# A change to a kernel

A Trainium2 kernel in raw Bass. Each change is traced through the code before it is run; then its result is given, and at the end why.

## The inputs

From the reference program:

~~~python
kernel_name = 'mk_seq_preln_d1_jaxref_r8_45c972'
~~~

The reference program's inputs, by name, type and shape:

~~~text
L0_attn_x: float32 [32, 256, 128]
L0_attn_Wq: float32 [4, 128, 128]
L0_attn_bq: float32 [4, 128]
L0_attn_Wk: float32 [4, 128, 128]
L0_attn_bk: float32 [4, 128]
L0_attn_Wv: float32 [4, 128, 128]
L0_attn_bv: float32 [4, 128]
L0_attn_Wo: float32 [4, 128, 128]
L0_attn_bo: float32 [4, 128]
L0_attn_u_bias: float32 [4, 16, 8]
L0_attn_W1: float32 [4, 512, 128]
L0_attn_b1: float32 [4, 512]
L0_attn_W2: float32 [4, 128, 512]
L0_attn_b2: float32 [4, 128]
L0_attn_ln1_w: float32 [4, 128]
L0_attn_ln1_b: float32 [4, 128]
L0_attn_ln2_w: float32 [4, 128]
L0_attn_ln2_b: float32 [4, 128]
L0_ffn_router_w: float32 [16, 128]
L0_ffn_correction_bias: float32 [16]
L0_ffn_gate_w: float32 [16, 128, 32]
L0_ffn_up_w: float32 [16, 128, 32]
L0_ffn_down_w: float32 [16, 32, 128]
L0_ffn_shared_gate_w: float32 [256, 128]
L0_ffn_shared_up_w: float32 [256, 128]
L0_ffn_shared_down_w: float32 [128, 256]
~~~

## The kernel

This version passes the check below. Parts that the changes do not touch are left out, as marked.

~~~python
from contextlib import ExitStack
from dataclasses import dataclass
import numpy as np
import concourse.bass as bass
from concourse import mybir
F32 = mybir.dt.float32
F32R = mybir.dt.float32r
BF16 = mybir.dt.bfloat16
ALU = mybir.AluOpType
ACT = mybir.ActivationFunctionType
AX_X = mybir.AxisListType.X
B, S, D = 32, 256, 128
H, HD = 16, 8
LAYERS, DI = 4, 512
T = S // 128
N = LAYERS * B
# ... lines 17 to 21 left out
ROWS = 64
# ... lines 23 to 25 left out
MROW = ROWS - 2
# ... lines 27 to 35 left out
LEAD, LAG = 1, 6
# ... lines 37 to 39 left out
V_BANK, F1_BANK, QK_BANK, PV_BANK, DOWN_BANK = 1, 5, 7, 1, 6
UP_BANK = (0, 6)
ROWS_BANK, PROJ_BANK, XN2_BANK = 0, 3, 7
X_STARTS = (0, 2, 4, 8, 12, 16, 20, 24, 28)
E, G, EH = 16, 4, 32
# ... lines 45 to 50 stand in the diff
EXP_SET, GELU_SET = "natural_log_exp_and_others", "gelu_and_others"
def wait_alone(eng, sem, value, apart):
    if not isinstance(value, int):
        eng.wait_ge(sem, value)
        eng.sem_inc(apart, 1)
    elif value > 0:
        eng.wait_ge(sem, value)
def bank_left(eng, *uses):
    for lives, sem, value in uses:
        if lives:
            eng.wait_ge(sem, value)
            return
def at_least(eng, sem, value):
    if not isinstance(value, int) or value > 0:
        eng.wait_ge(sem, value)
def capped(value, most):
    return min(value, most) if isinstance(value, int) else value
# ... lines 68 to 76 left out
def product_of_parts(pe, out, w, x):
    pe.matmul(out, w[0], x[0], start=True, stop=False)
    pe.matmul(out, w[1], x[0], start=False, stop=False)
    return pe.matmul(out, w[0], x[1], start=False, stop=True)
def position_tables():
# ... lines 82 to 87 left out
    turn = np.stack([np.broadcast_to(s8[None][per], whole).reshape(128, S),
                     np.broadcast_to(c8[None][per], whole).reshape(128, S)], axis=1).astype(np.float32)
    parts = f32r_parts(np.ascontiguousarray(np.concatenate([cos, sin], axis=1).T))
    keys = np.zeros((TILES, HD, LANE, S), np.float32)
    for c, p in enumerate(PARTS_K):
# ... lines 93 to 95 left out
    half, row, col = np.arange(64), np.arange(64)[:, None], np.arange(128)[None, :]
# ... lines 97 to 109 left out
    eye = np.eye(128, dtype=np.float32)
    return {"c_turn": turn.reshape(128, -1), "c_keys": keys, "c_eye": eye, "c_halves": halves}
# ... lines 112 to 130 left out
def early_parts(nc, ctx):
    def sb(name, shape, dt=F32):
        return ctx.enter_context(nc.sbuf_tensor(name, shape, dt))
    def sem(name):
        return ctx.enter_context(nc.semaphore(name))
    return Early(
# ... lines 137 to 139 left out
        rstd=sb("erstd", [128, GT]), xn=sb("exn", [128, GT, D]),
        landed=sem("early_landed"), second_landed=sem("second_landed"),
        x1_ready=sem("x1_ready"), stats_done=sem("estats_done"), mv_ready=sem("emv_ready"),
        ve_ready=sem("eve_ready"), rstd_ready=sem("erstd_ready"), xn_ready=sem("exn_ready"))
def layers_program(nc, a, h_all, ex):
    with ExitStack() as ctx:
        def sb(name, shape, dt=F32):
            return ctx.enter_context(nc.sbuf_tensor(name, shape, dt))
        def sem(name):
            return ctx.enter_context(nc.semaphore(name))
        bank = ctx.enter_context(nc.psum_tensor("bank", [128, 8, 512], F32))
# ... lines 151 to 165 left out
        eye = eye_t[:]
# ... lines 167 to 169 left out
        expo = sb("expo", [128, 16])
# ... lines 171 to 220 left out
        apart_dve, apart_pool = (sem(f"apart_{e}") for e in ("dve", "pool"))
# ... lines 222 to 278 left out
        down_done = sem("down_done")
# ... lines 280 to 284 left out
        SLOTS = range(-LEAD, N + LAG)
        def layer(n):
            return n // B
        def live(n):
            return 0 <= n < N
# ... lines 290 to 293 left out
        def _(sp):
            def rows_of_x(c):
                lo, hi = X_STARTS[c], (X_STARTS + (B,))[c + 1]
                sp.dma_start(h_all[:, lo:hi], x_tiles[:, lo:hi]).then_inc(x_landed[c], 16)
# ... lines 298 to 301 left out
            sp.dma_start(eye, a["c_eye"]).then_inc(first_landed, 16)
# ... lines 303 to 329 left out
            def experts_early():
                sp.dma_start(ex.w_in[:], a["w_in"]).then_inc(ex.landed, 16)
                sp.dma_start(ex.w_router[:], a["router"]).then_inc(ex.landed, 16)
                sp.dma_start(ex.bias_rows[:], a["correction"].rearrange("(o e) -> o e", o=1).broadcast_to([128, E])
                             ).then_inc(ex.landed, 16)
                sp.dma_start(ex.eye[:], a["c_eye"]).then_inc(ex.landed, 16)
# ... lines 336 to 399 left out
        def _(pe):
# ... lines 401 to 406 left out
            def f2(n):
# ... lines 408 to 415 left out
                product_of_parts(pe, bank[:, QK_BANK, S:2 * S], w(1), x).then_inc(qk_done, 1)
# ... lines 417 to 423 left out
            def m_mask(k, half):
                heads = 4 if k < 2 else 2
                for b in range(TILES):
                    rows = slice(b * ROWS, (b + 1) * ROWS)
# ... lines 428 to 431 left out
            def m_masks(n, k):
                if k == 0:
                    bank_left(pe, (live(n), max_done[4], n + 1))
                    bank_left(pe, (live(n - 3), h1_ready, n - 2), (live(n), max_done[4], n + 1))
                elif k == 1:
                    bank_left(pe, (live(n - 5), h2_ready, n - 4))
                    bank_left(pe, (live(n - 4), xn2T_ready, n - 3), (live(n + 1), cosines_used, n + 2))
                elif k == 2:
                    bank_left(pe, (live(n - 2), exp_done[0], n - 1))
                    bank_left(pe, (live(n + 2), xn1T_ready, n + 3), (live(n - 2), exp_done[0], n - 1))
                elif k == 3:
                    bank_left(pe, (live(n), max_done[2], n + 1))
                elif k == 4:
                    bank_left(pe, (live(n - 2), exp_done[4], n - 1))
                elif k == 5:
                    bank_left(pe, (live(n - 5), gelu_done, FC * (n - 5) + 2))
                    bank_left(pe, (live(n - 3), context_out, n - 2), (live(n + 1), v_ready, n + 2))
                m_mask(k, 0)
                if k >= 2:
                    m_mask(k, 1)
            def m_scores(n, k):
                r, b0 = n % RING, M_BANK[k]
                if k == M_FIRST:
                    pe.wait_ge(stack_landed[r], 16 * STACK_DMAS * (n // RING + 1))
                    pe.wait_ge(rot_landed[r], 16 * NP * (n // RING + 1))
                t, heads = (0, 4) if k < 2 else (1, 2)
                p0, wide = heads * (k - 2 * t), 512 // heads
                for i in range(heads):
                    if heads == 4 and i == 1:
                        m_mask(k, 1)
                    for b in range(TILES):
                        rows = slice(b * ROWS, b * ROWS + MROW)
                        last = pe.matmul(bank[:, b0 + b, i * wide:(i + 1) * wide],
                                         qstack[rows, r, p0 + i, t * 128:(t + 1) * 128],
                                         kstack[rows, r, p0 + i, 0:wide], start=False, stop=True,
                                         skip_group_check=True)
                last.then_inc(scores_done[k], 1)
# ... lines 469 to 475 left out
            def a_mask(k, half):
                heads = 2 if k % 3 < 2 else 4
                for b in range(TILES):
                    rows = slice(b * ROWS, (b + 1) * ROWS)
# ... lines 480 to 502 left out
            def a_scores(n, k):
# ... lines 504 to 506 left out
                half, kind = k // 3, k % 3
                heads, q0, kt = (2, 0, 0) if kind < 2 else (4, 128, 1)
                p0, wide = 4 * half + (2 * kind if kind < 2 else 0), 512 // heads
                for i in range(heads):
                    if heads == 4 and i == 1:
                        a_mask(k, 1)
                    for b in range(TILES):
                        rows = slice(b * ROWS, (b + 1) * ROWS)
# ... lines 515 to 558 left out
            def up(n, part):
# ... lines 560 to 565 left out
                for c in (2 * part, 2 * part + 1):
                    last = product_of_parts(pe, bank[:, UP_BANK[part], (c % 2) * S:(c % 2 + 1) * S],
# ... lines 568 to 570 left out
            def down(n, t):
                if t == 0:
                    pe.wait_ge(gelu_done, FC * (n + 1))
                    if n == 0:
                        pe.wait_ge(later_landed, 16 * LATER_DMAS)
                    if n == B:
                        pe.wait_ge(w_rest_landed, 16 * REST_DMAS)
                    bank_left(pe, (live(n + 3), exp_done[5], n + 4), (live(n), gelu_done, FC * (n + 1)))
                for c in range(FC):
                    last = pe.matmul(bank[:, DOWN_BANK, t * 128:(t + 1) * 128], hidden[:, c, t * 128:(t + 1) * 128],
                                     w_2[:, layer(n), c], start=(c == 0), stop=(c == FC - 1))
                if t == 1:
                    last.then_inc(down_done, 1)
            pe.wait_ge(first_landed, 32)
            for s in SLOTS:
# ... lines 586 to 589 left out
                if live(s - 2):
                    m_masks(s - 2, 2)
                if live(s - 4):
                    a_scores(s - 4, 1)
                if live(s - 2):
                    m_scores(s - 2, 2)
# ... lines 596 to 599 left out
                if live(s - 2):
                    m_masks(s - 2, 1)
                if live(s - 2):
                    m_scores(s - 2, 1)
# ... lines 604 to 607 left out
                if live(s - 2):
                    m_masks(s - 2, 3)
                if live(s - 2):
                    m_scores(s - 2, 3)
                if live(s - 2):
                    m_masks(s - 2, 4)
                if live(s - 2):
                    m_scores(s - 2, 4)
# ... lines 616 to 622 left out
                    up(s - 6, 0)
                if live(s - 5):
                    b3(s - 5)
                if live(s - 4):
# ... lines 627 to 640 stand in the diff
                    a_masks(s - 3, 0)
                if live(s - 1):
                    m_scores(s - 1, 5)
                if live(s - 3):
# ... lines 645 to 649 left out
                if live(s - 6):
                    down(s - 6, 0)
# ... lines 652 to 657 left out
                if live(s - 6):
                    down(s - 6, 1)
        @block.scalar
        def _(act):
# ... lines 662 to 677 left out
            def split_first(n):
# ... lines 679 to 681 left out
                for src in range(2):
                    last = act.activation(base[:, n % 2, 0, src], bank[:, QK_BANK, src * S:(src + 1) * S], ACT.Identity,
                                          bias=b_cols[:, layer(n), src:src + 1])
                last.then_inc(qk_first, 1)
            def context_copy(n):
# ... lines 687 to 690 left out
                act.copy(ctxT_raw[:].rearrange("p g c -> p (g c)"), bank[:, PV_BANK, :]).then_inc(context_out, 1)
# ... lines 692 to 696 left out
            def gelu(n):
                if n == 0:
                    act.wait_ge(later_landed, 16 * LATER_DMAS)
                for c in range(FC):
                    act.wait_ge(up_done[c // 2], n + 1)
                    if c == 0:
                        at_least(act, down_done, n)
                    act.activation(hidden[:, c], bank[:, UP_BANK[c // 2], (c % 2) * S:(c % 2 + 1) * S], ACT.Gelu,
                                   bias=b_1[:, layer(n), c:c + 1]).then_inc(gelu_done, 1)
            def place_keys(r):
                act.copy(kstack[:, r], keys_f.unsqueeze(1).broadcast_to([128, PLACES, S])).then_inc(keys_placed, 1)
# ... lines 708 to 748 left out
        def _(dve):
            dve.memset(expo[:], -0.5).then_inc(expo_filled, 1)
# ... lines 751 to 763 left out
            def norm_stats(stats, mv, stats_sem, mv_sem, n):
# ... lines 765 to 771 left out
            def norm_apply(xn, mv, rstd, rstd_sem, used_sem, xn_sem, n):
                dve.wait_ge(rstd_sem, n + 1)
                at_least(dve, used_sem, n)
                for t in range(T):
                    dve.tensor_scalar(xn[:, t], h_all[:, n % B, t], mv[:, t, 0:1], rstd[:, t:t + 1],
                                      ALU.subtract, ALU.mult).then_inc(xn_sem, 1)
# ... lines 778 to 789 left out
            def turn_cosines(n):
                dve.wait_ge(qk_first, n + 1)
                at_least(dve, turn_landed, 64 * n)
                dve.scalar_tensor_tensor(turn_c[:], bank[:, QK_BANK, 0:S], b_cols[:, layer(n), 2:3], turn[:, 1],
                                         ALU.add, ALU.mult).then_inc(cosines_used, 1)
            def turn_sines(n):
                dve.wait_ge(qk_first, n + 1)
                at_least(dve, rot_ready, n)
                dve.scalar_tensor_tensor(turn_s[:], bank[:, QK_BANK, 0:S], b_cols[:, layer(n), 2:3], turn[:, 0],
                                         ALU.add, ALU.mult).then_inc(sines_used, 1)
# ... lines 800 to 833 left out
            def resid_1(n):
# ... lines 835 to 837 left out
                dve.tensor_tensor(h, bank[:, PROJ_BANK, 0:S], h, ALU.add).then_inc(h1_ready, 1)
            def experts_stats():
# ... lines 840 to 842 left out
                dve.tensor_tensor(h, w_1[:].rearrange("p (c d) -> p c d", c=GT), h, ALU.add).then_inc(ex.x1_ready, 1)
                dve.wait_ge(ex.x1_ready, 1)
                for t in range(GT):
                    last = dve.bn_stats(ex.stats[:, t], h_all[:, t // 2, t % 2])
                last.then_inc(ex.stats_done, 1)
                dve.wait_ge(ex.stats_done, 1)
                for t in range(GT):
                    last = dve.bn_aggr(ex.mv[:, t], ex.stats[:, t])
                last.then_inc(ex.mv_ready, 1)
            def experts_stats_second():
# ... lines 853 to 855 left out
                dve.tensor_tensor(h, turn[:].rearrange("p b (t d) -> p (b t) d", t=T), h, ALU.add).then_inc(ex.x1_ready, 1)
                dve.wait_ge(ex.x1_ready, 2)
                for t in range(GT):
                    last = dve.bn_stats(ex.stats[:, t], h_all[:, 2 + t // 2, t % 2])
                last.then_inc(ex.stats_done, 1)
                dve.wait_ge(ex.stats_done, 2)
                dve.wait_ge(ex.xn_ready, 1)
                for t in range(GT):
                    last = dve.bn_aggr(ex.mv[:, t], ex.stats[:, t])
                last.then_inc(ex.mv_ready, 1)
            def experts_norm():
                dve.wait_ge(ex.rstd_ready, 1)
# ... lines 868 to 870 left out
                last.then_inc(ex.xn_ready, 1)
            def resid_2(n):
                h = h_all[:, n % B].rearrange("p t c -> p (t c)")
                dve.wait_ge(b2_added, n + 1)
                dve.wait_ge(down_done, n + 1)
                dve.tensor_tensor(h, bank[:, DOWN_BANK, 0:S], h, ALU.add).then_inc(h2_ready, 1)
            for s in SLOTS:
# ... lines 878 to 901 left out
                if s == -1:
# ... lines 903 to 907 left out
                    dve.tensor_tensor(b_cols[:, :, 2:3], b_cols[:, :, 2:3], u_cols[:], ALU.add).then_inc(consts_cast, 1)
# ... lines 909 to 931 left out
        def _(pool):
            def power_in(n):
# ... lines 934 to 939 left out
                pool.tensor_tensor(rstd1[:], ve1[:], expo[:, 0:2 * T], ALU.pow).then_inc(rstd1_ready, 1)
            def power(ve, mv, rstd, mv_sem, ve_sem, rstd_sem, n):
                pool.wait_ge(mv_sem, n + 1)
                pool.tensor_scalar(ve[:, 0:T], mv[:, :, 1], EPS_LAYER, None, ALU.add).then_inc(ve_sem, 1)
                pool.wait_ge(ve_sem, n + 1)
                pool.tensor_tensor(rstd[:, 0:T], ve[:, 0:T], expo[:, 0:T], ALU.pow).then_inc(rstd_sem, 1)
            def split_qkv(ly):
# ... lines 947 to 952 left out
                pool.tensor_tensor(w_now[:, ly % 2, 1], w, high.bitcast(F32), ALU.subtract).then_inc(weights_now, 1)
# ... lines 954 to 976 left out
            def turned(n):
# ... lines 978 to 980 left out
                pool.tensor_tensor(turn_x[:], turn_s[:], turn_x[:], ALU.add).then_inc(rot_ready, 1)
# ... lines 982 to 996 left out
            def normalize_context(n):
                pool.wait_ge(inv_ready, n + 1)
                pool.wait_ge(num_landed, 32 * (n + 1))
                pool.tensor_tensor(ctx_num[:], ctx_num[:], ctx_den[:], ALU.mult).then_inc(ctxT_ready, 1)
            def add_row(n, rows, landed, dmas, read_sem, value, added_sem):
# ... lines 1002 to 1006 left out
                h = h_all[:, n % B]
                pool.tensor_tensor(h, h, rows[:, layer(n)].unsqueeze(1).broadcast_to([128, T, D]), ALU.add
# ... lines 1009 to 1023 left out
            for s in SLOTS:
# ... lines 1025 to 1034 left out
                if s in (N + 4, N + 5):
                    g = s - N - 3
                    pool.wait_ge(ex.mv_ready, g)
                    pool.tensor_scalar(ex.ve[:], ex.mv[:, :, 1], 1e-5, None, ALU.add).then_inc(ex.ve_ready, 1)
                    pool.wait_ge(ex.ve_ready, g)
                    at_least(pool, ex.xn_ready, g - 1)
                    pool.tensor_tensor(ex.rstd[:], ex.ve[:], expo[:, 0:GT], ALU.pow).then_inc(ex.rstd_ready, 1)
                if live(s + 1) and 0 < s + 1 < B:
                    power_in(s + 1)
                if live(s + 1) and s + 1 >= B:
                    power(ve1, mv1, rstd1, mv1_ready, ve1_ready, rstd1_ready, s + 1)
# ... lines 1046 to 1049 left out
                if live(s - 5):
                    power(ve2, mv2, rstd2, mv2_ready, ve2_ready, rstd2_ready, s - 5)
# ... lines 1052 to 1059 left out
def experts_program(nc, a, h_all, out, ex):
    with ExitStack() as ctx:
        def sb(name, shape, dt=F32):
            return ctx.enter_context(nc.sbuf_tensor(name, shape, dt))
        def sem(name):
            return ctx.enter_context(nc.semaphore(name))
        bank = ctx.enter_context(nc.psum_tensor("ebank", [128, 8, 512], F32))
        NG = NT // GT
        w_in, w_router, bias_rows = ex.w_in, ex.w_router, ex.bias_rows
        eye, stats, mv, ve, rstd, xn = ex.eye, ex.stats, ex.mv, ex.ve, ex.rstd, ex.xn
# ... lines 1070 to 1076 stand in the diff
        xT_parts = sb("exT_parts", [128, 2, 2, GT, 128], F32R)
        score = sb("score", [128, GT, E])
        biased = sb("biased", [128, GT, E])
        larger = sb("larger", [128, GT * G, 2])
        smaller = sb("smaller", [128, GT * G, 2])
# ... lines 1082 to 1088 left out
        cand = sb("cand", [128, GT, E + 4])
        ctop = sb("ctop", [128, GT, 8])
        crep = sb("crep", [128, GT, 8])
        cout = sb("cout", [128, GT, E + 4])
        chosen = sb("chosen", [128, GT, E])
        wsel = sb("wsel", [128, GT, E])
# ... lines 1095 to 1108 stand in the diff
        xT_ready = sem("exT_ready")
        weights_split = sem("weights_split")
        xT_high = sem("xT_high")
        xT_low = sem("xT_low")
        logits_done = sem("logits_done")
        score_ready = sem("score_ready")
# ... lines 1115 to 1276 stand in the diff
            dve.memset(gs[:, :, 0:6], HIGH)
            dve.memset(gs[:, :, 10:14], LOW)
            dve.memset(grep[:], HIGH)
            dve.memset(cand[:, :, E:E + 4], HIGH)
            dve.memset(crep[:], HIGH).then_inc(filled, 1)
            dve.wait_ge(filled, 1)
            dve.wait_ge(ex.landed, 16 * EX_DMAS)
            dve.tensor_copy(w_in_parts[:, 0], w_in[:]).then_inc(weights_split, 1)
# ... lines 1285 to 1309 stand in the diff
                ins.then_inc(route, 1)
                wait_alone(dve, route, ROUTE * q + step[0], apart_dve)
            def routing_groups_1(q):
                step[0] = 0
                dve.wait_ge(score_ready, q + 1)
                link(q, dve.tensor_tensor(biased[:], score[:], bias_rows[:].unsqueeze(1).broadcast_to([128, GT, E]),
                                          ALU.add))
                v = biased[:].rearrange("p t (g a b) -> p (t g) a b", g=G, a=2)
                dve.tensor_tensor(larger[:], v[:, :, 0], v[:, :, 1], ALU.max)
                link(q, dve.tensor_tensor(smaller[:], v[:, :, 0], v[:, :, 1], ALU.min))
                dve.tensor_tensor(tops[:, 0], larger[:, :, 0], larger[:, :, 1], ALU.max)
                dve.tensor_tensor(tops[:, 1], larger[:, :, 0], larger[:, :, 1], ALU.min)
                link(q, dve.tensor_tensor(tops[:, 2], smaller[:, :, 0], smaller[:, :, 1], ALU.max))
                link(q, dve.tensor_tensor(tops[:, 1], tops[:, 1], tops[:, 2], ALU.max))
                link(q, dve.tensor_tensor(gs[:, :, 6:10], tops[:, 0].rearrange("p (t g) -> p t g", g=G),
                                          tops[:, 1].rearrange("p (t g) -> p t g", g=G), ALU.add))
                for t in range(GT):
                    last = dve.max(gtop[:, t], gs[:, t, 6:14])
                link(q, last)
                link(q, dve.tensor_copy(grep[:, :, 0:2], gtop[:, :, 0:2]))
            def routing_groups_2(q):
                for t in range(GT):
                    last = dve.match_replace(gout[:, t], grep[:, t], gs[:, t, 0:10], LOW)
                link(q, last)
# ... lines 1334 to 1340 stand in the diff
                                          pen[:].unsqueeze(3).broadcast_to([128, GT, G, E // G]), ALU.add))
                for t in range(GT):
                    last = dve.max(ctop[:, t], cand[:, t, 0:E])
                link(q, last)
                link(q, dve.tensor_copy(crep[:, :, 0:4], ctop[:, :, 0:4]))
                for t in range(GT):
                    last = dve.match_replace(cout[:, t], crep[:, t], cand[:, t], LOW / 2)
                link(q, last)
                link(q, dve.tensor_tensor(chosen[:], cout[:, :, 0:E], cand[:, :, 0:E], ALU.not_equal))
# ... lines 1350 to 1423 stand in the diff
    def i(name):
        return np.asarray(inputs[name])
    heads = np.empty((TILES, PLACES), np.int64)
    for hd in range(H):
        half, c, j = hd // 8, hd % 8 // 2, hd % 2
        heads[c % TILES, (2 * half + j) * 2 + c // TILES] = hd
    feature = (heads[:, None, :] * HD + np.arange(HD)[None, :, None]).reshape(D)
    wq, bq, u = i("L0_attn_Wq"), i("L0_attn_bq"), i("L0_attn_u_bias").reshape(LAYERS, D)
    arrays = {
# ... lines 1433 to 1435 left out
        "b_cols": np.stack([bq[:, feature], i("L0_attn_bk")[:, feature], bq[:, feature]], axis=1).reshape(LAYERS * 3, D).T,
# ... lines 1437 to 1444 left out
        "ln_cols": np.stack([i("L0_attn_ln1_w"), i("L0_attn_ln1_b"), i("L0_attn_ln2_w"), i("L0_attn_ln2_b")],
                            axis=1).reshape(LAYERS * 4, D).T,
        "router": i("L0_ffn_router_w").T,
        "correction": i("L0_ffn_correction_bias"),
        "w_in": np.concatenate([i("L0_ffn_gate_w").transpose(1, 0, 2).reshape(D, E * EH),
                                i("L0_ffn_shared_gate_w").T,
                                i("L0_ffn_up_w").transpose(1, 0, 2).reshape(D, E * EH),
                                i("L0_ffn_shared_up_w").T], axis=1),
        "w_down": np.concatenate([i("L0_ffn_down_w").reshape(E * EH, D), i("L0_ffn_shared_down_w").T], axis=0),
# ... lines 1454 to 1457 left out
    a = {name[3:]: nc.dram_tensor(name, x.shape, mybir.dt.from_np(x.dtype), kind="ExternalInput").ap()
         for name, x in arrays.items()}
    out = nc.dram_tensor("out", (B, S, D), F32, kind="ExternalOutput").ap()
    with nc.sbuf_tensor("h_all", [128, B, T, D], F32) as h_all:
        with ExitStack() as ctx:
            ex = early_parts(nc, ctx)
            layers_program(nc, a, h_all, ex)
            experts_program(nc, a, h_all, out, ex)
    r = run_bass_kernel_spmd(nc, [arrays], core_ids=[0])
    return r.results[0]["out"]
~~~

## The check

Each version is built for the chip and then run in the instruction-level simulator with its race detector on. The run must end, and the outputs must be finite and agree with the reference within bounds. A version can fail by a data race, a semaphore race, a deadlock, NaN or inf, wrong values, a read of memory that it has not written, or a refusal by the build. The simulator fills memory that was never written with NaN and refuses most reads of bytes that still belong to an earlier tile. The race detector takes semaphore waits and drains, with what follows from them, as order. Queue order serves between TensorE's matmuls and transposes, except in the row-tile case below; on another engine it does not order a compute instruction's write after an earlier compute instruction's read, whatever the distance. It also counts as data races, when nothing orders them, two engines on one PSUM bank and 32-partition quadrant, reads included; two matmuls from different row tiles of one tiling mode into one bank and quadrant; and two Pool instructions in which different Q7 cores both read or both write the same 16 partitions, the cores being counted from each operand's start partition. A wait on an engine's compute instruction covers its earlier compute instructions. Most reads of SBUF or PSUM bytes last written under another tensor's name are refused, padding included.

## Change 1, to the kernel above

~~~diff
--- before.py
+++ after.py
@@ -45,6 +45,8 @@
 HS = 256
 NT = B * T
 GU = E * EH + HS
+FE, FR = GU // 128, E * EH // 128
+DOWN_ORDER = tuple(range(FR, FE)) + tuple(range(FR))
 GT = 4
 EX_DMAS = 5
 HIGH, LOW = 3.0e38, -3.0e38
@@ -627,14 +629,14 @@
                     pv(s - 4, 1)
                 if live(s - 4):
                     pv(s - 4, 0)
+                if live(s - 2):
+                    m_masks(s - 2, 0)
+                if live(s - 2):
+                    m_scores(s - 2, 0)
                 if live(s - 3):
                     a_masks(s - 3, 5)
                 if live(s - 3):
                     a_scores(s - 3, 5)
-                if live(s - 2):
-                    m_masks(s - 2, 0)
-                if live(s - 2):
-                    m_scores(s - 2, 0)
                 if live(s - 1):
                     m_masks(s - 1, 5)
                 if live(s - 3):
@@ -1070,7 +1072,7 @@
         x1_ready, stats_done, mv_ready = ex.x1_ready, ex.stats_done, ex.mv_ready
         ve_ready, rstd_ready, xn_ready = ex.ve_ready, ex.rstd_ready, ex.xn_ready
         w_in_parts = sb("w_in_parts", [128, 2, 2 * GU], F32R)
-        w_down = sb("w_down", [128, GU // 128, D])
+        w_down = sb("w_down", [128, FE, D])
         expo = sb("eexpo", [128, GT])
         xin = sb("xin", [128, 2, GT, D])
         xT = sb("exT", [128, 2, GT, 128])
@@ -1095,14 +1097,15 @@
         wsum = sb("wsum", [128, GT])
         wsum1 = sb("wsum1", [128, GT])
         winv = sb("winv", [128, GT])
-        combine = sb("combine", [128, 2, GT, E])
-        gate_act = sb("gate_act", [128, 2, GU])
-        act_all = sb("act_all", [128, 2, GU])
-        hw = sb("hw", [128, 2, E * EH])
-        hT = sb("hT", [128, GU // 128, 128])
+        combine = sb("combine", [128, E, GT])
+        rows = sb("rows", [E * GT, 2, 128])
+        factors = sb("factors", [128, FR, GT * 128])
+        gate_act = sb("gate_act", [128, 2, GT * 128])
+        hw = sb("hw", [128, 2, FE, GT * 128])
         ot = sb("ot", [128, 2, GT, D])
+        rows_kept = nc.dram_tensor("rows_kept", (2, E, GT * 128), F32, kind="Internal").ap()
         weights_landed = sem("weights_landed")
-        apart_dve, apart_pool, apart_sp = (sem(f"eapart_{e}") for e in ("dve", "pool", "sp"))
+        apart_dve = sem("eapart_dve")
         xin_landed = [sem(f"xin_landed{i}") for i in range(2)]
         filled = sem("filled")
         xn_turned = sem("exn_turned")
@@ -1115,162 +1118,175 @@
         route = sem("route")
         route_end = sem("route_end")
         combine_ready = sem("combine_ready")
+        combine_turned = sem("combine_turned")
+        rows_ready = sem("rows_ready")
+        rows_stored = sem("rows_stored")
+        factors_landed = sem("factors_landed")
         in_done = sem("in_done")
         table_probe = sb("etable_probe", [128, 1])
         etables_loaded = sem("etables_loaded")
         gate_ready = sem("gate_ready")
         act_ready = sem("act_ready")
         hw_ready = sem("hw_ready")
-        h_turned = sem("h_turned")
-        hT_ready = sem("hT_ready")
         down_done = sem("edown_done")
         out_ready = sem("out_ready")
         out_landed = [sem(f"out_landed{i}") for i in range(2)]
         h_groups = h_all[:].rearrange("p b t d -> p (b t) d").rearrange("p (q t) d -> p q t d", t=GT)
-        h_tiles = h_all[:].rearrange("p b t d -> p (b t) d")
         x_groups = a["x"].rearrange("b (t p) d -> (b t) p d", p=128).rearrange("(q t) p d -> q p t d", t=GT)
         out_groups = out.rearrange("b (t p) d -> (b t) p d", p=128).rearrange("(q t) p d -> q p t d", t=GT)
         ROUTE, GROUP_LINKS = 17, 10
-        def live(n):
-            return not isinstance(n, int) or 0 <= n < NG
-        def live_tile(n):
-            return not isinstance(n, int) or 0 <= n < NT
-        def slots(eng, slot):
-            for q in range(-2, NG + 1):
-                slot(q, q % 2)
+        IN_BANKS, TURN_BANK, OUT_BANK = 3, 6, 7
+        LOGITS, FACTORS = 2 * D, 2 * D + GT * E
+        SPREAD = 128 // EH
+        def live(q):
+            return 0 <= q < NG
+        SLOTS = range(-1, NG + 2)
         block = ctx.enter_context(nc.Block())
         @block.sync
         def _(sp):
             sp.dma_start(w_down[:], a["w_down"].rearrange("(c p) n -> p c n", p=128)).then_inc(weights_landed, 16)
-            def load(q, v):
-                if live(q):
-                    wait_alone(sp, x1_ready, q - 1, apart_sp)
-                    sp.dma_start(xin[:, v % 2], x_groups[q]).then_inc(xin_landed[v % 2], 16)
-            def slot(q, v):
-                if not (isinstance(q, int) and q < -1):
-                    load(q + 3, v + 3)
-                if live(q - 1):
-                    wait_alone(sp, out_ready, GT * q, apart_sp)
-                    sp.dma_start(out_groups[q - 1], ot[:, (v - 1) % 2]).then_inc(out_landed[(v - 1) % 2], 16)
-            slots(sp, slot)
+            def load(q):
+                sp.wait_ge(x1_ready, q - 1)
+                sp.dma_start(xin[:, q % 2], x_groups[q]).then_inc(xin_landed[q % 2], 16)
+            def spread(q):
+                sp.wait_ge(rows_ready, q + 1)
+                at_least(sp, factors_landed, 16 * SPREAD * (q - 1))
+                sp.dma_start(rows_kept[q % 2].rearrange("e (t n) -> (e t) n", t=GT), rows[:, q % 2]
+                             ).then_inc(rows_stored, 16)
+                sp.wait_ge(rows_stored, 16 * (q + 1))
+                at_least(sp, hw_ready, FR * q)
+                for e in range(SPREAD):
+                    sp.dma_start(factors[e * EH:(e + 1) * EH],
+                                 rows_kept[q % 2].rearrange("(f e) n -> e f n", e=SPREAD)[e:e + 1]
+                                 .broadcast_to([EH, FR, GT * 128])).then_inc(factors_landed, 16)
+            def store(q):
+                sp.wait_ge(out_ready, GT * q + GT // 2)
+                sp.dma_start(out_groups[q][:, 0:GT // 2], ot[:, q % 2, 0:GT // 2]).then_inc(out_landed[q % 2], 16)
+                sp.wait_ge(out_ready, GT * (q + 1))
+                sp.dma_start(out_groups[q][:, GT // 2:GT], ot[:, q % 2, GT // 2:GT]).then_inc(out_landed[q % 2], 16)
+            for q in SLOTS:
+                if live(q):
+                    spread(q)
+                if live(q + 3):
+                    load(q + 3)
+                if live(q - 2):
+                    store(q - 2)
             for r in range(2):
-                sp.wait_ge(out_landed[r], 16 * (NG // 2))
+                sp.wait_ge(out_landed[r], 32 * (NG // 2))
         @block.tensor
         def _(pe):
             pe.wait_ge(ex.landed, 16 * EX_DMAS)
             def x_turn(q):
                 pe.wait_ge(xn_ready, q + 1)
+                at_least(pe, xT_ready, q)
+                for t in range(GT):
+                    last = pe.transpose(bank[:, TURN_BANK, t * 128:(t + 1) * 128], xn[:, t], eye[:])
+                last.then_inc(xn_turned, 1)
+            def router(q):
+                pe.wait_ge(xT_ready, q + 1)
                 at_least(pe, score_ready, q)
-                at_least(pe, out_ready, GT * (q - 1) - 2)
                 for t in range(GT):
-                    last = pe.transpose(bank[:, 6, t * 128:(t + 1) * 128], xn[:, t], eye[:])
-                last.then_inc(xn_turned, 1)
-            def router(q, v):
-                pe.wait_ge(xT_ready, q + 1)
-                at_least(pe, out_ready, GT * (q - 1) - 1)
-                for t in range(GT):
-                    last = pe.matmul(bank[:, 6, t * E:(t + 1) * E], xT[:, v % 2, t], w_router[:],
-                                     start=True, stop=True)
+                    last = pe.matmul(bank[:, OUT_BANK, LOGITS + t * E:LOGITS + (t + 1) * E], xT[:, q % 2, t],
+                                     w_router[:], start=True, stop=True)
                 last.then_inc(logits_done, 1)
-            def product(n, v, u, i):
-                if i == 0:
-                    at_least(pe, act_ready, n - 1)
-                if n == 0 and i == 0:
+            def product(q, f):
+                n = FE * q + f
+                b = 2 * (n % IN_BANKS)
+                at_least(pe, act_ready, n - IN_BANKS + 1)
+                if n == 0:
                     pe.wait_ge(weights_split, 2)
-                if u == 0 and i == 0:
-                    pe.wait_ge(xT_low, n // GT + 1)
-                last = product_of_parts(pe, bank[:, 3 * (u % 2) + i, :],
-                                        [xT_parts[:, v % 2, p, u] for p in range(2)],
-                                        [w_in_parts[:, p, i * 512:(i + 1) * 512] for p in range(2)])
-                if i == 2:
-                    last.then_inc(in_done, 1)
-            def h_turn(n, u, half):
-                if half == 0:
-                    pe.wait_ge(hw_ready, n + 1)
-                    at_least(pe, hT_ready, 2 * n)
-                else:
-                    pe.wait_ge(hT_ready, 2 * n + 1)
-                for i in range(3):
-                    c = 3 * half + i
-                    src = hw[:, u % 2, c * 128:(c + 1) * 128] if c < E * EH // 128 else \
-                        act_all[:, u % 2, c * 128:(c + 1) * 128]
-                    last = pe.transpose(bank[:, 7, i * 128:(i + 1) * 128], src, eye[:])
-                last.then_inc(h_turned, 1)
-            def down(n):
-                pe.wait_ge(hT_ready, 2 * (n + 1))
+                if f == 0:
+                    pe.wait_ge(xT_low, q + 1)
+                x = [xT_parts[:, q % 2, p].rearrange("p t c -> p (t c)") for p in range(2)]
+                for i in range(2):
+                    c = i * GU + f * 128
+                    last = product_of_parts(pe, bank[:, b + i, :], [w_in_parts[:, p, c:c + 128] for p in range(2)], x)
+                last.then_inc(in_done, 1)
+            def combine_turn(q):
+                pe.wait_ge(combine_ready, q + 1)
+                at_least(pe, rows_ready, q)
+                pe.transpose(bank[0:E * GT, OUT_BANK, FACTORS:FACTORS + 128], combine[:].rearrange("p e t -> p (e t)"),
+                             eye[:]).then_inc(combine_turned, 1)
+            def down(q, t):
+                n = GT * q + t
+                if t == 0:
+                    pe.wait_ge(act_ready, FE * (q + 1))
                 if n == 0:
                     pe.wait_ge(weights_landed, 16)
-                at_least(pe, out_ready, n)
-                pe.wait_ge(xT_ready, min((n + 2) // GT + 2, NG))
-                pe.wait_ge(score_ready, min((n + 1) // GT + 2, NG))
-                for c in range(GU // 128):
-                    last = pe.matmul(bank[:, 6, 0:D], hT[:, c], w_down[:, c], start=(c == 0),
-                                     stop=(c == GU // 128 - 1))
+                at_least(pe, out_ready, n - 1)
+                for i, c in enumerate(DOWN_ORDER):
+                    if t == 0 and c < FR:
+                        pe.wait_ge(hw_ready, FR * q + c + 1)
+                    last = pe.matmul(bank[:, OUT_BANK, n % 2 * D:(n % 2 + 1) * D], hw[:, q % 2, c, t * 128:(t + 1) * 128],
+                                     w_down[:, c], start=(i == 0), stop=(i == FE - 1))
                 last.then_inc(down_done, 1)
-            def slot(q, v):
-                for u in range(GT):
-                    n = GT * q + u
-                    if live(q):
-                        product(n, v, u, 0)
-                    if u == 0 and live(q + 1):
-                        x_turn(q + 1)
-                    if u == 1 and live(q + 1):
-                        router(q + 1, v + 1)
-                    if live_tile(n - 2):
-                        h_turn(n - 2, u, 0)
-                    if live(q):
-                        product(n, v, u, 1)
-                    if live_tile(n - 2):
-                        h_turn(n - 2, u, 1)
-                    if live(q):
-                        product(n, v, u, 2)
-                    if live_tile(n - 2):
-                        down(n - 2)
-            slots(pe, slot)
+            for q in SLOTS:
+                if live(q + 1):
+                    x_turn(q + 1)
+                if live(q):
+                    product(q, 0)
+                if live(q):
+                    combine_turn(q)
+                if live(q + 1):
+                    router(q + 1)
+                if live(q - 1):
+                    down(q - 1, 0)
+                if live(q):
+                    product(q, 1)
+                if live(q):
+                    product(q, 2)
+                if live(q - 1):
+                    down(q - 1, 1)
+                if live(q):
+                    product(q, 3)
+                if live(q - 1):
+                    down(q - 1, 2)
+                if live(q):
+                    product(q, 4)
+                if live(q):
+                    product(q, 5)
+                if live(q - 1):
+                    down(q - 1, 3)
         @block.scalar
         def _(act):
-            def half_out(n, half):
-                act.wait_ge(h_turned, 2 * n + half + 1)
-                if half == 0:
-                    at_least(act, down_done, n)
-                act.copy(hT[:, 3 * half:3 * half + 3].rearrange("p c n -> p (c n)"), bank[:, 7, 0:384]
-                         ).then_inc(hT_ready, 1)
             def load_table(count, function):
                 at_least(act, etables_loaded, count)
                 act.activation(table_probe[:], expo[:, 0:1], function).then_inc(etables_loaded, 1)
+            def xT_out(q):
+                act.wait_ge(xn_turned, q + 1)
+                at_least(act, in_done, FE * (q - 1))
+                act.copy(xT[:, q % 2].rearrange("p t c -> p (t c)"), bank[:, TURN_BANK, :]).then_inc(xT_ready, 1)
+                act.wait_ge(xT_ready, q + 1)
+                act.copy(xT_parts[:, q % 2, 0], xT[:, q % 2]).then_inc(xT_high, 1)
+            def gate(q, f):
+                n = FE * q + f
+                act.wait_ge(in_done, n + 1)
+                at_least(act, act_ready, n - 1)
+                act.activation(gate_act[:, n % 2], bank[:, 2 * (n % IN_BANKS), :], ACT.Silu).then_inc(gate_ready, 1)
+            def rows_out(q):
+                act.wait_ge(combine_turned, q + 1)
+                at_least(act, rows_stored, 16 * (q - 1))
+                act.copy(rows[:, q % 2], bank[0:E * GT, OUT_BANK, FACTORS:FACTORS + 128]).then_inc(rows_ready, 1)
+            def scores(q):
+                load_table(2 * q, ACT.Sigmoid)
+                act.wait_ge(logits_done, q + 1)
+                at_least(act, combine_ready, q)
+                act.activation(score[:].rearrange("p t e -> p (t e)"), bank[:, OUT_BANK, LOGITS:LOGITS + GT * E],
+                               ACT.Sigmoid).then_inc(score_ready, 1)
+                load_table(2 * q + 1, ACT.Silu)
             act.wait_ge(filled, 1)
-            def slot(q, v):
-                for u in range(GT):
-                    n = GT * q + u
-                    if live_tile(n - 1):
-                        act.wait_ge(in_done, n)
-                        at_least(act, act_ready, n - 2)
-                        b = 3 * ((u - 1) % 2)
-                        act.activation(gate_act[:, (u - 1) % 2],
-                                       bank[:, b:b + 3].rearrange("p b c -> p (b c)")[:, 0:GU], ACT.Silu
-                                       ).then_inc(gate_ready, 1)
-                    if u == 1 and live(q + 1):
-                        load_table(2 * (q + 1), ACT.Sigmoid)
-                    if live_tile(n - 2):
-                        half_out(n - 2, 0)
-                    if u == 1 and live(q + 1):
-                        act.wait_ge(logits_done, q + 2)
-                        at_least(act, combine_ready, q + 1)
-                        act.activation(score[:].rearrange("p t e -> p (t e)"), bank[:, 6, 0:GT * E], ACT.Sigmoid
-                                       ).then_inc(score_ready, 1)
-                    if u == 0 and live(q + 1):
-                        act.wait_ge(xn_turned, q + 2)
-                        at_least(act, in_done, GT * q)
-                        act.copy(xT[:, (v + 1) % 2].rearrange("p t c -> p (t c)"), bank[:, 6, :]
-                                 ).then_inc(xT_ready, 1)
-                    if live_tile(n - 2):
-                        half_out(n - 2, 1)
-                    if u == 1 and live(q + 1):
-                        load_table(2 * (q + 1) + 1, ACT.Silu)
-                    if u == 0 and live(q + 1):
-                        act.wait_ge(xT_ready, q + 2)
-                        act.copy(xT_parts[:, (v + 1) % 2, 0], xT[:, (v + 1) % 2]).then_inc(xT_high, 1)
-            slots(act, slot)
+            for q in SLOTS:
+                if live(q + 1):
+                    xT_out(q + 1)
+                if live(q):
+                    gate(q, 0)
+                if live(q):
+                    rows_out(q)
+                if live(q + 1):
+                    scores(q + 1)
+                for f in range(1, FE):
+                    if live(q):
+                        gate(q, f)
         @block.vector
         def _(dve):
             dve.memset(expo[:], -0.5)
@@ -1285,25 +1301,19 @@
             dve.wait_ge(weights_split, 1)
             dve.tensor_tensor(w_in_parts[:, 1], w_in[:], w_in_parts[:, 0].bitcast(F32), ALU.subtract
                               ).then_inc(weights_split, 1)
-            def residual(q, v):
-                dve.wait_ge(xin_landed[v % 2], 16 * (q // 2))
+            def residual(q):
+                dve.wait_ge(xin_landed[q % 2], 16 * (q // 2))
                 h = h_groups[:, q]
-                dve.tensor_tensor(h, xin[:, v % 2], h, ALU.add).then_inc(x1_ready, 1)
-                wait_alone(dve, x1_ready, q + 1, apart_dve)
+                dve.tensor_tensor(h, xin[:, q % 2], h, ALU.add).then_inc(x1_ready, 1)
+                dve.wait_ge(x1_ready, q + 1)
                 for t in range(GT):
                     last = dve.bn_stats(stats[:, t], h_groups[:, q, t])
                 last.then_inc(stats_done, 1)
-                wait_alone(dve, stats_done, q + 1, apart_dve)
+                dve.wait_ge(stats_done, q + 1)
+                dve.wait_ge(xn_ready, q)
                 for t in range(GT):
                     last = dve.bn_aggr(mv[:, t], stats[:, t])
                 last.then_inc(mv_ready, 1)
-            def norm(q):
-                dve.wait_ge(rstd_ready, q + 1)
-                at_least(dve, xn_turned, q)
-                for t in range(GT):
-                    last = dve.tensor_scalar(xn[:, t], h_groups[:, q, t], mv[:, t, 0:1], rstd[:, t:t + 1],
-                                             ALU.subtract, ALU.mult)
-                last.then_inc(xn_ready, 1)
             step = [0]
             def link(q, ins):
                 step[0] += 1
@@ -1334,7 +1344,7 @@
                 link(q, dve.tensor_tensor(kept[:], gout[:, :, 6:10], gs[:, :, 6:10], ALU.is_equal))
                 link(q, dve.tensor_scalar(pen[:], kept[:], LOW, None, ALU.mult))
                 assert step[0] == GROUP_LINKS, step[0]
-            def routing_experts(q, v):
+            def routing_experts(q):
                 step[0] = GROUP_LINKS
                 link(q, dve.tensor_tensor(cand[:, :, 0:E].rearrange("p t (g k) -> p t g k", g=G),
                                           biased[:].rearrange("p t (g k) -> p t g k", g=G),
@@ -1350,74 +1360,92 @@
                 link(q, dve.tensor_tensor(wsel[:], chosen[:], score[:], ALU.mult))
                 link(q, dve.tensor_reduce(wsum[:], wsel[:], AX_X, ALU.add))
                 assert step[0] == ROUTE, step[0]
-            def weights_of_experts(q, v):
+            def weights_of_experts(q):
                 dve.tensor_scalar(wsum1[:], wsum[:], 1e-20, None, ALU.add).then_inc(route_end, 1)
                 dve.wait_ge(route_end, 2 * q + 1)
                 dve.reciprocal(winv[:], wsum1[:]).then_inc(route_end, 1)
                 dve.wait_ge(route_end, 2 * q + 2)
-                at_least(dve, hw_ready, GT * (q - 1))
-                dve.tensor_tensor(combine[:, v % 2], wsel[:], winv[:].unsqueeze(2).broadcast_to([128, GT, E]),
-                                  ALU.mult).then_inc(combine_ready, 1)
-            def gating(n, u):
-                g = bank[:, 3 * (u % 2):3 * (u % 2) + 3].rearrange("p b c -> p (b c)")
-                at_least(dve, h_turned, 2 * (n - 1))
-                at_least(dve, hw_ready, n - 1)
+                at_least(dve, combine_turned, q)
+                dve.tensor_tensor(combine[:].rearrange("p e t -> p t e"), wsel[:],
+                                  winv[:].unsqueeze(2).broadcast_to([128, GT, E]), ALU.mult).then_inc(combine_ready, 1)
+            def gating(q, f):
+                n = FE * q + f
+                at_least(dve, down_done, GT * (q - 1))
                 dve.wait_ge(gate_ready, n + 1)
-                dve.tensor_tensor(act_all[:, u % 2], g[:, GU:2 * GU], gate_act[:, u % 2], ALU.mult
+                dve.tensor_tensor(hw[:, q % 2, f], bank[:, 2 * (n % IN_BANKS) + 1, :], gate_act[:, n % 2], ALU.mult
                                   ).then_inc(act_ready, 1)
-            def result(n, v, u):
+            def result(q, t):
+                n = GT * q + t
                 dve.wait_ge(down_done, n + 1)
-                if u == 0 and not (isinstance(n, int) and n < 2 * GT):
-                    dve.wait_ge(out_landed[v % 2], 16 * (n // (2 * GT)))
-                dve.tensor_tensor(ot[:, v % 2, u], bank[:, 6, 0:D], h_tiles[:, n], ALU.add).then_inc(out_ready, 1)
-            def slot(q, v):
-                for u in range(GT):
-                    n = GT * q + u
-                    if live_tile(n - 3):
-                        result(n - 3, v if u == 3 else v - 1, (u - 3) % GT)
-                    if u == 1 and live(q):
-                        weights_of_experts(q, v)
-                    if live_tile(n - 1):
-                        gating(n - 1, u - 1)
-                    if u == 0 and live(q):
-                        routing_experts(q, v)
-                    if u == 1 and live(q + 2) and q + 2 > 1:
-                        residual(q + 2, v + 2)
-                    if u == 2 and live(q + 1):
-                        routing_groups_1(q + 1)
-                    if u == 3 and live(q + 1):
-                        routing_groups_2(q + 1)
-                    if u == 3 and live(q + 2) and q + 2 > 1:
-                        norm(q + 2)
-            norm(1)
-            slots(dve, slot)
+                if t == 0:
+                    at_least(dve, out_landed[q % 2], 32 * (q // 2))
+                dve.tensor_tensor(ot[:, q % 2, t], bank[:, OUT_BANK, n % 2 * D:(n % 2 + 1) * D], h_groups[:, q, t],
+                                  ALU.add).then_inc(out_ready, 1)
+            for q in SLOTS:
+                if live(q - 2):
+                    result(q - 2, 3)
+                if live(q + 2) and q + 2 > 1:
+                    residual(q + 2)
+                if live(q):
+                    gating(q, 0)
+                if live(q + 1):
+                    routing_groups_1(q + 1)
+                if live(q - 1):
+                    result(q - 1, 0)
+                if live(q):
+                    gating(q, 1)
+                if live(q):
+                    gating(q, 2)
+                if live(q + 1):
+                    routing_groups_2(q + 1)
+                if live(q - 1):
+                    result(q - 1, 1)
+                if live(q):
+                    gating(q, 3)
+                if live(q + 1):
+                    routing_experts(q + 1)
+                if live(q - 1):
+                    result(q - 1, 2)
+                if live(q):
+                    gating(q, 4)
+                if live(q + 1):
+                    weights_of_experts(q + 1)
+                if live(q):
+                    gating(q, 5)
         @block.gpsimd
         def _(pool):
             pool.wait_ge(filled, 1)
-            def slot(q, v):
-                for u in range(GT):
-                    n = GT * q + u - 1
-                    if u == 2 and live(q + 2) and q + 2 > 1:
-                        wait_alone(pool, mv_ready, q + 3, apart_pool)
-                        pool.tensor_scalar(ve[:], mv[:, :, 1], 1e-5, None, ALU.add).then_inc(ve_ready, 1)
-                        pool.wait_ge(ve_ready, q + 3)
-                        pool.tensor_tensor(rstd[:], ve[:], expo[:], ALU.pow).then_inc(rstd_ready, 1)
-                    if u == 1 and live(q + 1):
-                        pool.wait_ge(xT_high, q + 2)
-                        at_least(pool, in_done, GT * q)
-                        p = (v + 1) % 2
-                        pool.tensor_tensor(xT_parts[:, p, 1], xT[:, p], xT_parts[:, p, 0].bitcast(F32),
-                                           ALU.subtract).then_inc(xT_low, 1)
-                    if live_tile(n):
-                        c = combine[:, (v if u > 0 else v - 1) % 2, (u - 1) % GT]
-                        if u == 1:
-                            pool.wait_ge(combine_ready, q + 1)
-                        pool.wait_ge(act_ready, n + 1)
-                        at_least(pool, h_turned, 2 * (n - 1))
-                        pool.tensor_tensor(hw[:, (u - 1) % 2].rearrange("p (e h) -> p e h", e=E),
-                                           act_all[:, (u - 1) % 2, 0:E * EH].rearrange("p (e h) -> p e h", e=E),
-                                           c.unsqueeze(2).broadcast_to([128, E, EH]), ALU.mult).then_inc(hw_ready, 1)
-            slots(pool, slot)
+            def low(q):
+                pool.wait_ge(xT_high, q + 1)
+                at_least(pool, in_done, FE * (q - 1))
+                pool.tensor_tensor(xT_parts[:, q % 2, 1], xT[:, q % 2], xT_parts[:, q % 2, 0].bitcast(F32), ALU.subtract
+                                   ).then_inc(xT_low, 1)
+            def power(q):
+                pool.wait_ge(mv_ready, q + 1)
+                pool.tensor_scalar(ve[:], mv[:, :, 1], 1e-5, None, ALU.add).then_inc(ve_ready, 1)
+                pool.wait_ge(ve_ready, q + 1)
+                pool.tensor_tensor(rstd[:], ve[:], expo[:], ALU.pow).then_inc(rstd_ready, 1)
+            def norm(q):
+                pool.wait_ge(rstd_ready, q + 1)
+                pool.wait_ge(xn_turned, q)
+                for t in range(GT):
+                    last = pool.tensor_scalar(xn[:, t], h_groups[:, q, t], mv[:, t, 0:1], rstd[:, t:t + 1],
+                                              ALU.subtract, ALU.mult)
+                last.then_inc(xn_ready, 1)
+            def weighted(q, f):
+                pool.wait_ge(factors_landed, 16 * SPREAD * (q + 1))
+                pool.wait_ge(act_ready, FE * q + f + 1)
+                pool.tensor_tensor(hw[:, q % 2, f], hw[:, q % 2, f], factors[:, f], ALU.mult).then_inc(hw_ready, 1)
+            for q in SLOTS:
+                if live(q + 1):
+                    low(q + 1)
+                if live(q + 2) and q + 2 > 1:
+                    power(q + 2)
+                if live(q + 2) and q + 2 > 0:
+                    norm(q + 2)
+                for f in range(FR):
+                    if live(q):
+                        weighted(q, f)
 def kernel(**inputs):
     import concourse.bacc as bacc
     from concourse.bass_utils import run_bass_kernel_spmd
~~~

### Trace

1. Hunks in order.
   - Constants: FE = 768/128 = 6, FR = 512/128 = 4, DOWN_ORDER = (4,5,0,1,2,3).
   - Layers, PE: `m_masks(s-2,0)` and `m_scores(s-2,0)` move ahead of `a_masks(s-3,5)` and `a_scores(s-3,5)`.
   - Experts buffers: `combine`, `gate_act` and `hw` are reshaped; `rows`, `factors` and DRAM `rows_kept` are new; `act_all` and `hT` go.
   - Semaphores: `combine_turned`, `rows_ready`, `rows_stored`, `factors_landed` replace `h_turned`, `hT_ready`.
   - Banks: products use 0 to 5, x transposes use 6, and bank 7 takes down (columns 0:256), logits (256:320) and factors (320:448).
   - SP, PE, ACT, DVE and Pool programs are rewritten around `SLOTS` -1 to NG+1. NT = 64, so NG = 16.

2. Layers swap. m(0) with n = s-2 waits `max_done[4]` at n+1; `m_scores(s-2,4)` stands earlier in the same slot, so the PE side of that producer precedes it. `h1_ready` at n-2 concerns an earlier tile. The bank table and the a-mask waits are left out, so bank sharing there cannot be decided from the print.

3. Space. Per partition, removed: combine 512, gate_act 6144, act_all 6144, hw 4096, hT 3072. Added: combine 256, rows 1024, factors 8192, gate_act 4096, hw 24576. Growth is about 18 KB. Printed tensors in this phase (h_all 32768, w_in_parts 12288, xT_parts 8192, xin, xT and ot at 4096 each, and the early parts) leave the sum far below 208 KiB.

4. Factor layout. `combine` is [p, e, t]; its transpose puts row e*4+t on partitions 0:64, matching `"e (t n) -> (e t) n"`. The spread uses `(f e)` with e of 4, giving expert 4f+e on partitions 32e to 32e+31. Chunk f of hw holds hidden features 128f onward, hence experts 4f to 4f+3. The values agree.

5. Factors DMA. `spread(1)` writes `factors` after `hw_ready` reaches 4, which is all four `weighted(0,f)`. Each group's count of 64 is complete before Pool starts it, so counts of two groups do not mix. The store to `rows_kept` is awaited by `rows_stored` at 16(q+1) before it is read, and its reuse waits 64(q-1). Those paths are ordered.

6. Output stores. `result(q,0)` waits `out_landed[q%2]` at 32*(q//2). For q = 2 that is 32, both halves of group 0. The store of group 2 starts only after results of group 2, so no other increments meet that wait.

7. Deadlock question, first trips. Slot -1:
   - PE x_turn(0) has xn_ready 1 from the early norm.
   - ACT xT_out(0), then scores(0) after router(0).
   - DVE routes group 0 and reaches combine_ready 1.
   - Pool does low(0), then norm(1) on xn_turned 1.

   Slot 0:
   - x_turn(1), product(0,0), combine_turn(0) on combine_ready 1, router(1).
   - ACT does xT_out(1), gate(0,0), rows_out(0), scores(1).
   - DVE residual(2) needs xin_landed[0] 16, loaded in SP slot -1, and xn_ready 2 from Pool's norm(1).

   Middle slot q: gating(q,0) needs down_done 4(q-1), reached by the last down of slot q-1. product(q,3) needs act_ready 6q+1, which is gating(q,0). No cycle appears.

8. Product banks. n = 6q+f uses banks 2(n%3) and 2(n%3)+1. `at_least(pe, act_ready, n - IN_BANKS + 1)` means gating of n-3 is done, the last reader of that pair; ACT reads only the even bank, and gating waits for gate_ready. Bank 6: x_turn(q) waits xT_ready at q, the copy that read it. Both close.

9. Bank 7. Three engines use it: PE writes logits, factors and down; ACT reads in `scores` and `rows_out`; DVE reads in `result`. PSUM rules in the Trainium skill hold that any two of TensorE, ScalarE and VectorE on one bank and 32-partition quadrant collide, disjoint columns included. So disjoint columns do not suffice, and each pair needs a semaphore.

10. Slot 0, PE: `combine_turn(0)` writes columns 320:448 on partitions 0:64 and raises combine_turned to 1. Next comes `router(1)`, which waits `xT_ready` at 2 and `score_ready` at 1, then writes columns 256:320 on all 128 partitions. ACT's `rows_out(0)` waits `combine_turned` at 1 and reads bank 7, partitions 0:64. Is that read ordered before router(1)?
    - xT_ready 2 comes from `xT_out(1)`, which stands before gate(0,0) and rows_out(0) on ACT.
    - score_ready 1 comes from scores(0) in slot -1.
    - `rows_ready` is waited on PE only in combine_turn, at q, so that wait comes in slot 1.

    Nothing makes router(1) wait for rows_out(0). Both become ready on the same transpose's completion. Quadrants 0 and 1 of bank 7 are read by ACT while PE writes them, unordered.

11. Logits against down. In slot 1, `router(2)` is followed by `down(0,0)`. The latter waits act_ready 6, weights_landed and hw_ready 1 to 4; out_ready at -1 is skipped. `scores(2)` reads columns 256:320 after logits_done 3. No wait on score_ready 3 stands before down(0,0), so this pair is unordered as well. The removed down did wait on `score_ready`.

12. Down against result. `down(0,1)` has n = 1 and `at_least(pe, out_ready, n - 1)` asks 0, which is skipped. `result(0,0)` reads columns 0:128 of bank 7 after down_done 1. Could the products between order it? product(1,1) and product(1,2) ask act_ready 5 and 6, up to gating(0,5). result(0,0) stands after gating(1,0), so they do not cover it. The two-column buffering keeps values apart but not the bank.

13. Pool. `norm` and `weighted` work on the same partitions per core, so Q7 cores do not cross. `hw` is changed in place after act_ready; down waits hw_ready for c < FR and act_ready for c = 4, 5. Those close.

14. Weighing. No refusal, deadlock or wrong layout was found in the printed lines. Three families of unordered bank 7 access were found, the first at slot 0 between router(1) and rows_out(0), repeating every slot. Columns differ, so values alone would look right, but the detector counts two engines on one bank and quadrant. The forecast is a data race as a PSUM bank conflict.

Verdict before the run: it fails with a data race (chance of passing: 4 in 100).

### Result

The version failed with a data race.

~~~text
PsumBankConflict: PSUM bank conflict (core 0): Activation READ(ebank) and the earlier PE WRITE(ebank) both use PSUM bank 7, partitions 0-31, and nothing orders them: the earlier instruction is PE instruction #23063 and engine Activation is only synchronized with PE instructions through #23059.
Prior Instruction I-54260 :  PE Matmult out=[dt.float32@ebank_set+3888:[[4096, 128], [1, 16]]] in=[dt.float32@w_router_set:[[16, 128], [1, 16]], dt.float32@exT_set+896:[[1024, 128], [1, 128]]] start_tensor_calc=True stop_tensor_calc=True tile_size=(128, 128) tile_position=(0, 0)  update:S[logits_done]++1
Current Instruction I-55698 : ACT TensorCopy wait:S[combine_turned]>=1 out=[dt.float32@rows_set:[[256, 64], [1, 128]]] in=[dt.float32@ebank_set+3904:[[4096, 64], [1, 128]]]  update:S[rows_ready]++1
~~~

## Trying a fix

Step 10: Prior I-54260 is `router(1)`'s last matmul, #23063; Current I-55698 is `rows_out(0)`, synchronized through #23059. Steps 11 and 12 hold too. Another slip: `combine_turn(q)` never awaits `result(q-2,3)`. PE needs waits on `rows_ready`, `score_ready` and `out_ready` at each bank 7 handover.

~~~diff
--- before.py
+++ after.py
@@ -1186,4 +1186,5 @@
                 pe.wait_ge(xT_ready, q + 1)
                 at_least(pe, score_ready, q)
+                at_least(pe, rows_ready, q)
                 for t in range(GT):
                     last = pe.matmul(bank[:, OUT_BANK, LOGITS + t * E:LOGITS + (t + 1) * E], xT[:, q % 2, t],
@@ -1205,4 +1206,5 @@
             def combine_turn(q):
                 pe.wait_ge(combine_ready, q + 1)
+                at_least(pe, out_ready, GT * (q - 1))
                 at_least(pe, rows_ready, q)
                 pe.transpose(bank[0:E * GT, OUT_BANK, FACTORS:FACTORS + 128], combine[:].rearrange("p e t -> p (e t)"),
@@ -1212,7 +1214,9 @@
                 if t == 0:
                     pe.wait_ge(act_ready, FE * (q + 1))
+                    pe.wait_ge(rows_ready, min(q + 2, NG))
+                    pe.wait_ge(score_ready, min(q + 3, NG))
                 if n == 0:
                     pe.wait_ge(weights_landed, 16)
-                at_least(pe, out_ready, n - 1)
+                at_least(pe, out_ready, n)
                 for i, c in enumerate(DOWN_ORDER):
                     if t == 0 and c < FR:
~~~

Every PE write to bank 7 now follows the last ACT or DVE read, and those readers inherit the order through PE's increments. The new risk is a deadlock: `down(q-1,1)` needs `result(q-1,0)`, behind `gating(q,0)` and the scores of q+1, both fed by earlier PE work; `down(q-1,2)` and `down(q-1,3)` need gatings of products already issued. The `min` caps cover the last groups. No space changes; a fault hidden behind the first conflict remains possible. Chance of passing: 86 in 100.

The patched version passed the check.

The check confirms that the three hunks together leave no conflict and no deadlock; none was tested alone, and the patched version was not run on a chip. The patch cures the fault with real waits. It gives up overlap between a `down` and the `result` before it: the two column halves remain, but each `down` now waits for the previous `result`. The new `rows_ready` wait in `down` repeats what `score_ready` implies up to q = 13, and for q = 15 it repeats what `down(14,0)` has already awaited; only for q = 14 does it add order.

## Why change 1 failed

The deciding rule is the check's, backed by the Trainium skill's PSUM page: two engines on one bank and quadrant collide, disjoint columns included.

Before the change, bank 6 held x transposes, logits and down results, and `down` waited on `out_ready` at n, `xT_ready` and `score_ready`; bank 7 passed between PE and ACT under `h_turned` and `hT_ready`.

On a chip, overlap raises `PSUM_COLLISION` and colliding reads mostly return wrong data, so the hazard is real; the actual overlap is not run.

The trace in hindsight. Step 10 decided it, naming the very pair the message prints.

Three statements are false. Step 10, "Both become ready on the same transpose's completion": only `rows_out(0)` waits `combine_turned`; `router(1)` waits `xT_ready` 2 and `score_ready` 1. Step 14, "repeating every slot": that pair exists for q = 0 to 14, 15 of 19 slots. Step 14, "values alone would look right": on a chip colliding reads mostly return wrong data.

Step 2 rested on left-out lines; that the patched version passes with the layers swap in place bears it out for the check.

Steps 11 and 12 named further conflicts, which the message does not confirm but the printed waits bear out. The trace missed a fourth family, `combine_turn(q)` against `result(q-2,3)`. That same read is also unordered against `router(q+1)`, `rows_out(q)` and `scores(q+1)`, and `rows_out(q)` is unordered against `down(q-1,0)`. The patched version orders all of them.

To carry over. When a change puts data that several engines touch into one PSUM bank, check for every two accesses by different engines to one bank and quadrant, reads included, that semaphore waits or drains, with what follows from them, order the two, whatever the columns.
